# Routing bookkeeping on the vector engine split into parts and interleaved with the attention chunks and the tail, with the last half-tanh issued earlier on the scalar engine

A Trainium2 kernel in raw Bass, reviewed for correctness before it was run.

## The reference

~~~python
import numpy as np
import jax
import jax.numpy as jnp
def _softmax(x, axis=-1):
    return jax.nn.softmax(x, axis=axis)
def _gelu(x):
    return jax.nn.gelu(x, approximate=True)
def _silu(x):
    return jax.nn.silu(x)
def _sigmoid(x):
    return jax.nn.sigmoid(x)
def _layernorm(x, axis=-1, eps=1e-05):
    m = jnp.mean(x, axis=axis, keepdims=True)
    v = jnp.var(x, axis=axis, keepdims=True)
    return (x - m) / jnp.sqrt(v + eps)
def _scatter_add(tgt, idx, src, axis=0):
    return tgt.at[idx].add(src)
def _segment_sum(src, seg, n):
    return jax.ops.segment_sum(src, seg, n)
kernel_name = 'mk_seq_preln_d1_jaxref_r8_eb6b20'
def setup_inputs(seed: int=0):
    np.random.seed(seed)
    _w = jnp.asarray
    def _L0_attn_setup():
        import jax, jax.numpy as jnp
        import numpy as np
        EMB = 128
        HEADS = 16
        HEAD_DIM = EMB // HEADS
        ROPE_BASE = 10000.0
        def rotate_half(x):
            x1 = x[..., ::2]
            x2 = x[..., 1::2]
            return jnp.stack((-x2, x1), axis=-1).reshape(x.shape)
        def rope_cos_sin(seq_len, head_dim):
            inv_freq = 1.0 / ROPE_BASE ** (jnp.arange(0, head_dim, 2, dtype=jnp.float32) / head_dim)
            pos = jnp.arange(seq_len, dtype=jnp.float32)
            freqs = jnp.outer(pos, inv_freq)
            emb = jnp.concatenate([freqs, freqs], -1)
            return (jnp.cos(emb)[None, None], jnp.sin(emb)[None, None])
        key = jax.random.key(seed)
        ks = jax.random.split(key, 5)
        B, S = (2, 256)
        x = jax.random.normal(ks[0], (B, S, EMB), dtype=jnp.float32)
        scale = EMB ** (-0.5)
        Wq = jax.random.normal(ks[1], (EMB, EMB), dtype=jnp.float32) * scale
        Wk = jax.random.normal(ks[2], (EMB, EMB), dtype=jnp.float32) * scale
        Wv = jax.random.normal(ks[3], (EMB, EMB), dtype=jnp.float32) * scale
        Wo = jax.random.normal(ks[4], (EMB, EMB), dtype=jnp.float32) * scale
        return {'x': x, 'Wq': Wq, 'Wk': Wk, 'Wv': Wv, 'Wo': Wo}
    _L0_attn_in = _L0_attn_setup()
    def _L0_ffn_setup():
        import jax, jax.numpy as jnp
        import numpy as np
        E = 16
        H = 128
        F = 256
        TOP_K = 1
        B, S = (2, 128)
        key = jax.random.key(seed)
        ks = jax.random.split(key, 7)
        s = 0.02
        return {'hidden_states': jax.random.normal(ks[0], (B, S, H), jnp.float32), 'w_router': jax.random.normal(ks[1], (E, H), jnp.float32) * s, 'gate_up_proj': jax.random.normal(ks[2], (E, H, 2 * F), jnp.float32) * s, 'down_proj': jax.random.normal(ks[3], (E, F, H), jnp.float32) * s, 'w_gate': jax.random.normal(ks[4], (F, H), jnp.float32) * s, 'w_up': jax.random.normal(ks[5], (F, H), jnp.float32) * s, 'w_down': jax.random.normal(ks[6], (H, F), jnp.float32) * s}
    _L0_ffn_in = _L0_ffn_setup()
    _d = {'L0_attn_x': _L0_attn_in['x'], 'L0_attn_Wq': _L0_attn_in['Wq'], 'L0_attn_Wk': _L0_attn_in['Wk'], 'L0_attn_Wv': _L0_attn_in['Wv'], 'L0_attn_Wo': _L0_attn_in['Wo'], 'L0_ffn_w_router': _L0_ffn_in['w_router'], 'L0_ffn_gate_up_proj': _L0_ffn_in['gate_up_proj'], 'L0_ffn_down_proj': _L0_ffn_in['down_proj'], 'L0_ffn_w_gate': _L0_ffn_in['w_gate'], 'L0_ffn_w_up': _L0_ffn_in['w_up'], 'L0_ffn_w_down': _L0_ffn_in['w_down']}
    _x0 = _d['L0_attn_x']
    _d['L0_attn_x'] = jax.random.normal(jax.random.fold_in(jax.random.key(seed), 1), (4, 512, 128), dtype=_x0.dtype)
    del _x0
    return _d
def reference(L0_attn_x, L0_attn_Wq, L0_attn_Wk, L0_attn_Wv, L0_attn_Wo, L0_ffn_w_router, L0_ffn_gate_up_proj, L0_ffn_down_proj, L0_ffn_w_gate, L0_ffn_w_up, L0_ffn_w_down):
    def _L0_attn_ref(x, Wq, Wk, Wv, Wo):
        import jax, jax.numpy as jnp
        import numpy as np
        EMB = 128
        HEADS = 16
        HEAD_DIM = EMB // HEADS
        ROPE_BASE = 10000.0
        def rotate_half(x):
            x1 = x[..., ::2]
            x2 = x[..., 1::2]
            return jnp.stack((-x2, x1), axis=-1).reshape(x.shape)
        def rope_cos_sin(seq_len, head_dim):
            inv_freq = 1.0 / ROPE_BASE ** (jnp.arange(0, head_dim, 2, dtype=jnp.float32) / head_dim)
            pos = jnp.arange(seq_len, dtype=jnp.float32)
            freqs = jnp.outer(pos, inv_freq)
            emb = jnp.concatenate([freqs, freqs], -1)
            return (jnp.cos(emb)[None, None], jnp.sin(emb)[None, None])
        B, S, E = x.shape
        def shape_heads(t):
            return t.reshape(B, S, HEADS, HEAD_DIM).transpose(0, 2, 1, 3)
        q = shape_heads(x @ Wq.T)
        k = shape_heads(x @ Wk.T)
        v = shape_heads(x @ Wv.T)
        cos, sin = rope_cos_sin(S, HEAD_DIM)
        q = q * cos + rotate_half(q) * sin
        k = k * cos + rotate_half(k) * sin
        scale = HEAD_DIM ** (-0.5)
        scores = jnp.einsum('bhqd,bhkd->bhqk', q, k) * scale
        causal = jnp.triu(jnp.ones((S, S), dtype=bool), k=1)
        scores = jnp.where(causal, -jnp.inf, scores)
        attn = jax.nn.softmax(scores, axis=-1)
        out = jnp.einsum('bhqk,bhkd->bhqd', attn, v)
        out = out.transpose(0, 2, 1, 3).reshape(B, S, E)
        return out @ Wo.T
    def _L0_ffn_ref(hidden_states, w_router, gate_up_proj, down_proj, w_gate, w_up, w_down):
        import jax, jax.numpy as jnp
        import numpy as np
        E = 16
        H = 128
        F = 256
        TOP_K = 1
        B, S = (2, 128)
        b, s, h = hidden_states.shape
        x = hidden_states.reshape(-1, h)
        logits = x @ w_router.T
        _, top_idx = jax.lax.top_k(logits, TOP_K)
        mask = jax.nn.one_hot(top_idx, E, dtype=logits.dtype).sum(axis=1)
        scores = jax.nn.sigmoid(logits) * mask
        masked_inputs = scores.T[:, :, None] * x[None, :, :]
        gate_up = jnp.einsum('eth,ehf->etf', masked_inputs, gate_up_proj)
        gate, up = jnp.split(gate_up, 2, axis=-1)
        expert_out = jnp.einsum('etf,efh->eth', up * jax.nn.silu(gate), down_proj)
        shared = jax.nn.silu(x @ w_gate.T) * (x @ w_up.T) @ w_down.T
        out = shared + expert_out.sum(axis=0)
        return out.reshape(b, s, h)
    x = L0_attn_x
    x = x + _L0_attn_ref(_layernorm(x, axis=-1), L0_attn_Wq, L0_attn_Wk, L0_attn_Wv, L0_attn_Wo)
    x = x + _L0_ffn_ref(_layernorm(x, axis=-1), L0_ffn_w_router, L0_ffn_gate_up_proj, L0_ffn_down_proj, L0_ffn_w_gate, L0_ffn_w_up, L0_ffn_w_down)
    return x
_drawn_inputs = setup_inputs
def setup_inputs(seed=0):
    import zlib
    import numpy as np
    out = dict(_drawn_inputs(seed))
    spreads = {}
    factors = {'L0_ffn_w_router': 8.0,
     'L0_ffn_gate_up_proj': 8.0,
     'L0_ffn_down_proj': 8.0,
     'L0_ffn_w_gate': 6.964,
     'L0_ffn_w_up': 6.929,
     'L0_ffn_w_down': 6.897}
    for name, (base, spread) in spreads.items():
        noise = np.random.default_rng([zlib.crc32(name.encode()), seed]).standard_normal(out[name].shape)
        drawn = base * np.exp(spread * noise) if base else spread * noise
        out[name] = jnp.asarray(drawn.astype(out[name].dtype))
    for name, factor in factors.items():
        out[name] = (out[name] * factor).astype(out[name].dtype)
    return out
~~~

## The kernel before

This version passed the check below.

Parts that the change does not touch are left out, as marked.

~~~python
from contextlib import ExitStack
import concourse.bass as bass
from concourse import mybir
F32 = mybir.dt.float32
BF16 = mybir.dt.bfloat16
I32 = mybir.dt.int32
ALU = mybir.AluOpType
ACT = mybir.ActivationFunctionType
AX = mybir.AxisListType
P = 128
B, S, E = 4, 512, 128
H, D = 16, 8
NE, F = 16, 256
T = B * S // P
TB = S // P
HU = 4
UB = H // HU
U = B * UB
SCALE = float(D) ** -0.5
EPS = 1e-5
PARTS = 6
KS = PARTS * D
MROW = 64
KM = MROW + 3 * HU
VC = 32
NT = B * S // P + NE
ROW = 2 * E + 1
NOBODY = 1 << 20
RING = 8
YRING = 4
CHUNKS = [(3, h, 1) for h in range(4)] + [(2, h, 1) for h in range(4)] + [(1, 0, 2), (1, 2, 2), (0, 0, 4)]
NC = len(CHUNKS)
PT_OFF = [0, HU * 512, HU * (512 + 384), HU * (512 + 384 + 256)]
PT_LEN = HU * (512 + 384 + 256 + 128)
LAST_CHUNK = [3, 7, 9, 10]
def width(block):
    return P * (block + 1)
def extras(u):
    b, g = divmod(u, UB)
    out = []
    if 0 < u < U:
        out += [(1, "pv", (u - 1, 2)), (2, "pv", (u - 1, 3)), (4 if u % UB in (0, 3) else 5, "ott", u - 1)]
    if g == 0 and 0 < b < B:
        out += [(3, "v", b)]
    if u + 1 < U:
        out += [(4, "mt", u + 1)]
    if u < U:
        out += [(6, "pv", (u, 0)), (10, "pv", (u, 1))]
    if g == 2 and b + 2 < B:
        out += [(8, "xn1t", b + 2)]
    if g == 3 and b + 2 < B:
        out += [(at, "proj", (b + 2, i)) for i, at in enumerate((0, 2, 6, 8))]
    if g == 0 and b > 0:
        out += [(8, "attnt", b - 1), (10, "wo", b - 1)]
    if g == 1 and b > 0:
        out += [(7, "xn2t", b - 1), (9, "logits", b - 1)]
    if g == 2 and b > 0:
        out += [(3, "rank", b - 1)]
    return sorted(out, key=lambda x: x[0])
PROLOGUE = [("xn1t", 0), ("proj0", 0), ("xn1t", 1), ("v", 0)] + [("proj", (1, i)) for i in range(4)] + [("mt", 0)]
LAST = B - 1
TAIL = [("pv", (U - 1, 2)), ("pv", (U - 1, 3)), ("gate", (0, 0)), ("ott", U - 1), ("gate", (0, 1)),
        ("attnt", LAST), ("up", (0, 0)), ("wo", LAST), ("up", (0, 1)), ("gate", (1, 0)), ("gate", (1, 1)),
        ("norm2", LAST), ("down", 0), ("up", (1, 0)), ("xn2t", LAST), ("up", (1, 1)), ("logits", LAST),
        ("down", 1), ("gate", (2, 0)), ("rank", LAST), ("expert_rows", LAST), ("gate", (2, 1)), ("up", (2, 0)),
        ("up", (2, 1)), ("gate", (3, 0)), ("down", 2), ("gate", (3, 1)), ("up", (3, 0)), ("up", (3, 1)),
        ("down", 3)]
ORDER = PROLOGUE + [(t, a) for u in range(U) for _, t, a in extras(u)] + TAIL
P0_USES = [x for x in ORDER if x[0] in ("xn1t", "v", "mt", "attnt", "xn2t")]
P1_USES = [x for x in ORDER if x[0] in ("proj", "ott", "wo", "logits", "rank")]
def p0(task, arg):
    return P0_USES.index((task, arg))
def p1(task, arg):
    return P1_USES.index((task, arg))
def block_kernel(nc, x_in, w_att_in, w_router, w_gu, w_dn, w_sh, w_shd, rot_in, ident_in, ident_mask_in,
                 sel_in, rank_in, small_in, out):
    q_scr = nc.dram_tensor("q_scr", [2, KS, H, S], BF16)
    k_scr = nc.dram_tensor("k_scr", [2, KS, H, S], BF16)
    rows_scr = nc.dram_tensor("rows_scr", [NT * P, ROW], F32)
    x_dram = x_in.rearrange("b (t p) d -> b p t d", p=P)
    out_rows = out.rearrange("b s d -> (b s) d")
    with ExitStack() as ctx:
        def sb(name, shape, dt=F32):
            return ctx.enter_context(nc.sbuf_tensor(name, shape, dt))
        def sem(name):
            return ctx.enter_context(nc.semaphore(name))
        def bank(name):
            return ctx.enter_context(nc.psum_tensor(name, [P, 512], F32))
        qst = sb("qst", [P, H, S], BF16)
        kst = sb("kst", [P, H, S], BF16)
        pt = sb("pt", [P, 2, PT_LEN])
        wgu_sb = sb("wgu_sb", [P, NE, 2 * F])
        wdn_sb = sb("wdn_sb", [P, NE, 2, E])
        vaug = sb("vaug", [P, TB, H, VC])
        xn2t = sb("xn2t", [P, B * S])
        rows = sb("rows", [P, T, ROW])
        x = rows[:, :, E:2 * E]
# ... lines 98 to 114 left out
        rankc = sb("rankc", [P, 3 * P], BF16)
        small = sb("small", [P, 2 * NE + NE * NE + NT])
        ties = small[:, 0:NE]
        full = small[:, NE:2 * NE]
        upto = small[:, 2 * NE:2 * NE + NE * NE].rearrange("p (e f) -> p e f", f=NE)
        tile_row = small[0:1, 2 * NE + NE * NE:]
        mx = sb("mx", [P, 2, TB, HU])
        mres = sb("mres", [P, TB, HU])
# ... lines 123 to 135 left out
        sg4 = sb("sg4", [P, TB])
        onehot = sb("onehot", [P, T, NE], BF16)
        zrow = sb("zrow", [P, ROW])
        pair = sb("pair", [P, NE, NE])
        count = sb("count", [P, NE])
        tiles = sb("tiles", [P, NE])
        tiles_new = sb("tiles_new", [P, NE])
        added = sb("added", [P, NE])
        ends = sb("ends", [P, NE])
        end_row = sb("end_row", [P, 1])
# ... lines 146 to 242 left out
        def _(sp):
# ... lines 244 to 253 left out
            def send_parts(n):
# ... lines 255 to 258 left out
                for to, r0, c, rep in ((q_to, 0, 0, 3), (q_to, 3, 1, 2), (q_to, 5, 2, 1)):
                    sp.dma_start(to[:, r0:r0 + rep, :],
                                 parts[:, c:c + 1, :].broadcast_to([P, rep, S])).then_inc(parts_sent, 16)
                sp.wait_ge(split_ready, 2 * n + 2)
                for to, r0, c, n_c in ((k_to, 0, 3, 3), (k_to, 3, 3, 2), (k_to, 5, 3, 1)):
# ... lines 264 to 317 left out
            for k in range(YRING):
                sp.wait_ge(y_sent[k], 16 * (NT // YRING))
        @block.tensor
        def _(pe):
# ... lines 322 to 355 left out
            def task(name, arg):
# ... lines 357 to 359 left out
                if (name, arg) in P1_USES:
                    if p1(name, arg) > 0:
                        pe.wait_ge(p1_read, p1(name, arg))
                if name == "xn1t":
                    pe.wait_ge(xn1_ready, arg + 1)
# ... lines 365 to 371 left out
                elif name == "proj":
                    n, i = arg
                    pe.wait_ge(p0_read, p0("xn1t", n) + 1)
                    pe.matmul(p1_bank[:, :], w_att[:, i, :], xnt[:, n % 2, :], start=True,
                              stop=True).then_inc(p1_full, 1)
                elif name == "v":
                    for t in range(TB):
# ... lines 379 to 400 left out
                elif name == "ott":
                    pe.wait_ge(ot_read, arg + 1)
                    transposes(p1_bank, ots[:, :].rearrange("p (t q) -> p t q", t=TB)).then_inc(p1_full, 1)
                elif name == "attnt":
                    pe.wait_ge(norm_done, UB * (arg + 1))
                    transposes(p0_bank, attn).then_inc(p0_full, 1)
                elif name == "wo":
                    pe.wait_ge(p0_read, p0("attnt", arg) + 1)
                    for t in range(TB):
                        mm = pe.matmul(p1_bank[:, t * P:(t + 1) * P], attnt[:, t * P:(t + 1) * P],
                                       w_att[:, 5, :], start=True, stop=True)
                    mm.then_inc(p1_full, 1)
                elif name == "xn2t":
                    pe.wait_ge(xn2_ready, arg + 1)
# ... lines 415 to 425 left out
                elif name == "up":
# ... lines 427 to 431 left out
                    pe.matmul(b_bank[c][:, :], wsh_sb[:, F + c * P:F + (c + 1) * P],
                              xn2t[:, b * S:(b + 1) * S], start=True, stop=True).then_inc(up_full, 1)
                elif name == "down":
                    b = arg
# ... lines 436 to 443 left out
                elif name == "rank":
# ... lines 445 to 451 left out
                    for t in range(TB):
                        mm = pe.matmul(r[:, t + 1:TB + 1, :], ones, hot[:, t:t + 1, :].broadcast_to([P, TB - t, NE]),
                                       start=False, stop=(t == TB - 1), skip_group_check=True)
                    mm.then_inc(p1_full, 1)
                elif name == "logits":
                    pe.wait_ge(p0_read, p0("xn2t", arg) + 1)
                    pe.wait_ge(c_loaded, 48)
                    for t in range(TB):
                        c = arg * TB + t
                        mm = pe.matmul(p1_bank[:, t * NE:(t + 1) * NE], xn2t[:, c * P:(c + 1) * P],
                                       wr_sb[:, :], start=True, stop=True)
                    mm.then_inc(p1_full, 1)
            pe.wait_ge(ident_loaded, 16)
            for name, arg in PROLOGUE:
# ... lines 466 to 512 left out
            def tile_down(r, k, e, fill=False):
# ... lines 514 to 520 left out
                mm.then_inc(y_full, 1)
            pe.wait_ge(experts_ready, 1)
            pe.wait_ge(base_done, B)
            pe.wait_ge(p0_read, len(P0_USES))
            pe.wait_ge(p1_read, len(P1_USES))
            def slot(r, k, n=RING, end=False):
                if n >= 3 and not (end and k > 2):
# ... lines 528 to 530 left out
                if not end:
                    tile_transpose(r, k, n < 2)
                if n >= 1 and not (end and k > 0):
                    tile_up(r, k - 1, expert_of(k - 1), n < 3)
                if not end:
                    load_expert(r, k)
            for k in range(RING):
                slot(0, k, k)
            with pe.Fori(1, NT // RING) as r:
                for k in range(RING):
                    slot(r, k)
            for k in range(4):
                slot(NT // RING, k, end=True)
        @block.scalar
        def _(act):
            def exp_chunk(u, i):
                block_, h0, n = CHUNKS[i]
                w, c, kt = width(block_), NC * u + i, 3 - block_
                act.wait_ge(b_full, c + 1)
                if i == 0 and u >= 2:
                    act.wait_ge(pv_done, TB * (u - 1))
                off = PT_OFF[kt] + h0 * w
                nc.scalar.activation(pt[:, u % 2, off:off + n * w], b_bank[c % 3][:, 0:n * w], ACT.Exp,
                                     scale=SCALE).then_inc(b_read, 1)
            def task(name, arg):
                if name == "pv":
                    u, kt = arg
                    if kt == TB - 1:
                        act.wait_ge(pv_done, TB * (u + 1))
                        if u > 0:
                            act.wait_ge(p1_full, p1("ott", u - 1) + 1)
                        nc.scalar.copy(ots[:, :], ot_bank[:, :]).then_inc(ot_read, 1)
                    return
                if (name, arg) not in P0_USES:
                    return
                act.wait_ge(p0_full, p0(name, arg) + 1)
                if name == "xn1t":
# ... lines 568 to 580 left out
                elif name == "attnt":
                    nc.scalar.copy(attnt[:, :], p0_bank[:, :]).then_inc(p0_read, 1)
                elif name == "xn2t":
                    nc.scalar.copy(xn2t[:, arg * S:(arg + 1) * S], p0_bank[:, :]).then_inc(p0_read, 1)
            def half_tanh(b):
                act.wait_ge(mx4_ready, b + 1)
                if b > 0:
                    act.wait_ge(rows_ready, b)
                nc.scalar.activation(th[:, :], mx4[:, :], ACT.Tanh, scale=0.5).then_inc(tanh_ready, 1)
            for name, arg in PROLOGUE:
                task(name, arg)
            for u in range(U):
                b, g = divmod(u, UB)
                todo = extras(u)
                for i in range(NC):
                    exp_chunk(u, i)
                    for after, name, arg in todo:
                        if min(after + 1, NC - 1) == i:
                            task(name, arg)
                    if g == 2 and b > 0 and i == 2:
                        half_tanh(b - 1)
            for name, arg in TAIL:
                if name == "gate":
                    b, c = arg
                    act.wait_ge(gate_full, 2 * b + c + 1)
                    if b > 0:
                        act.wait_ge(sh_mul, 2 * (b - 1) + c + 1)
                    nc.scalar.activation(shg[:, c, :], a_bank[c][:, :], ACT.Silu).then_inc(sh_silu, 1)
                elif name == "rank":
                    half_tanh(arg)
                else:
                    task(name, arg)
            def tile_xt(r, k, fill=False):
                act.wait_ge(xt_full, r * RING + (k + 1))
                if not fill:
                    act.wait_ge(h_full, r * RING + (k - 1))
                nc.scalar.copy(xt[:, k % 2, :], [p0_bank, p1_bank][k % 2][:, 0:P]).then_inc(xt_ready, 1)
            def tile_silu(r, k, fill=False):
                act.wait_ge(h_full, r * RING + (k + 1))
                if not fill:
                    act.wait_ge(hh_ready, r * RING + (k - 1))
                nc.scalar.activation(sg[:, k % 2, :], a_bank[k % 2][:, 0:F], ACT.Silu).then_inc(silu_ready, 1)
            def tile_ht(r, k, fill=False):
                act.wait_ge(ht_full, r * RING + (k + 1))
                if not fill:
                    act.wait_ge(y_full, r * RING + (k - 1))
                nc.scalar.copy(ht[:, k % 2, :, :],
                               b_bank[k % 2][:, 0:F].rearrange("p (c n) -> p c n", c=2)).then_inc(ht_ready, 1)
            def slot(r, k, n=RING, end=False):
                if n >= 2 and not (end and k > 1):
                    tile_silu(r, k - 2, n < 4)
                if n >= 3 and not (end and k > 2):
                    tile_ht(r, k - 3, n < 5)
                if not end:
                    tile_xt(r, k, n < 2)
            for k in range(RING):
                slot(0, k, k)
            with act.Fori(1, NT // RING) as r:
                for k in range(RING):
                    slot(r, k)
            for k in range(3):
                slot(NT // RING, k, end=True)
        @block.vector
        def _(dve):
            marks = [0]
            def mark(ins):
                marks[0] += 1
                ins.then_inc(v_chain, 1)
                return marks[0]
            def after(n):
                dve.wait_ge(v_chain, n)
            def link(ins):
                after(mark(ins))
            def reduce_chunk(u, i):
                block_, h0, n = CHUNKS[i]
                w, c = width(block_), NC * u + i
                dve.wait_ge(a_full, c + 1)
                nc.vector.tensor_reduce(mx[:, u % 2, block_, h0:h0 + n],
                                        a_bank[c % 2][:, 0:n * w].rearrange("p (j w) -> p j w", j=n),
                                        AX.X, ALU.max).then_inc(a_read, 1)
            split_mark = [0]
            def split_maxima(u, i):
                m = mx[:, u % 2, :, :]
                if i > 0:
                    after(split_mark[0])
                if i == 0:
                    dve.wait_ge(a_read, NC * (u + 1))
                    if u > 0:
                        dve.wait_ge(p0_full, p0("mt", u - 1) + 1)
                    ins = nc.vector.tensor_scalar(mparts[:, :, 0, :], m, -1.0, None, ALU.mult)
                elif i == 1:
                    ins = nc.vector.scalar_tensor_tensor(out=mres[:, :, :], in0=m, scalar=-1.0,
                                                         in1=mparts[:, :, 0, :], op0=ALU.mult, op1=ALU.subtract)
                elif i == 2:
                    ins = nc.vector.tensor_copy(mparts[:, :, 1, :], mres[:, :, :])
                else:
                    nc.vector.tensor_tensor(mparts[:, :, 2, :], mres[:, :, :], mparts[:, :, 1, :],
                                            ALU.subtract).then_inc(mparts_ready, 1)
                    return
                split_mark[0] = mark(ins)
            ln_count = [0]
            def ln_stats(n, which):
# ... lines 683 to 686 left out
                for t in range(TB):
                    m = mark(nc.vector.bn_stats(stats[:, t, :], x[:, n * TB + t, :]))
                after(m)
                for t in range(TB):
                    m = mark(nc.vector.bn_aggr(mv[:, k % 2, t, :], stats[:, t, :]))
                after(m)
                nc.vector.tensor_scalar(var[:, k % 2, :], mv[:, k % 2, :, 1], EPS, None, ALU.add).then_inc(var_ready, 1)
            def ln_apply(n, which, k=None):
                k = ln_count[0] - 1 if k is None else k
                dve.wait_ge(rstd_ready, k + 1)
                to, ready = (xn1, xn1_ready) if which == 0 else (xn2, xn2_ready)
                if n > 0:
                    if which == 0:
                        dve.wait_ge(p0_full, p0("xn1t", n - 1) + 1)
                    else:
                        dve.wait_ge(rows_ready, n)
                for t in range(TB):
                    ins = nc.vector.tensor_scalar(to[:, t, :], x[:, n * TB + t, :], mv[:, k % 2, t, 0:1],
                                                  rstd[:, k % 2, t:t + 1], ALU.subtract, ALU.mult)
                ins.then_inc(ready, 1)
            def rope(n, i):
                qk, part = divmod(i, 2)
                dve.wait_ge(p1_full, p1("proj", (n, i)) + 1)
                if n > 0 and part == 0:
                    dve.wait_ge(split_ready, 2 * n)
                nc.vector.tensor_tensor((t1, t2)[part][:, qk, :], p1_bank[:, :], rot_sb[:, part, :],
                                        ALU.mult).then_inc(p1_read, 1)
            def rope0(i):
                qk, part = divmod(i, 2)
                dve.wait_ge(proj0_full, i + 1)
                nc.vector.tensor_tensor((t1, t2)[part][:, qk, :], proj0_bank[i][:, :], rot_sb[:, part, :],
                                        ALU.mult).then_inc(proj0_read, 1)
            def split0(qk, i):
                a, r = t1[:, qk, :], t2[:, qk, :]
                c = 3 * qk
                if i == 0:
                    dve.wait_ge(proj0_read, 2 * qk + 2)
                    ins = nc.vector.tensor_tensor(a, a, r, ALU.add)
                else:
                    after(split0_mark[qk])
                    if i == 1:
                        ins = nc.vector.tensor_copy(parts[:, c, :], a)
                    elif i == 2:
                        ins = nc.vector.tensor_tensor(r, a, parts[:, c, :], ALU.subtract)
                    elif i == 3:
                        ins = nc.vector.tensor_copy(parts[:, c + 1, :], r)
                    else:
                        nc.vector.tensor_tensor(parts[:, c + 2, :], r, parts[:, c + 1, :],
                                                ALU.subtract).then_inc(split_ready, 1)
                        return
                split0_mark[qk] = mark(ins)
            split0_mark = [0, 0]
            def normalise(u):
                b, g = divmod(u, UB)
                dve.wait_ge(p1_full, p1("ott", u) + 1)
                v = p1_bank[:, :].rearrange("p (t j c) -> p t j c", t=TB, c=VC)
                link(nc.vector.reciprocal(rc[:, :, :], v[:, :, :, D]))
                if g == 0 and b > 0:
                    dve.wait_ge(p0_full, p0("attnt", b - 1) + 1)
                nc.vector.tensor_tensor(
                    attn[:, :, g * HU * D:(g + 1) * HU * D].rearrange("p t (j d) -> p t j d", d=D),
                    v[:, :, :, 0:D], rc[:, :, :].unsqueeze(3).broadcast_to([P, TB, HU, D]),
                    ALU.mult).then_inc(norm_done, 1)
                dve.wait_ge(norm_done, u + 1)
                dve.sem_inc(p1_read, 1)
            def residual(b):
                dve.wait_ge(p1_full, p1("wo", b) + 1)
                xs = x[:, b * TB:(b + 1) * TB, :]
                nc.vector.tensor_tensor(xs, xs, p1_bank[:, :].rearrange("p (t e) -> p t e", e=E),
                                        ALU.add).then_inc(p1_read, 1)
                dve.wait_ge(p1_read, p1("wo", b) + 1)
                ln_stats(b, 1)
            def route(b):
                dve.wait_ge(p1_full, p1("logits", b) + 1)
                dve.wait_ge(c_loaded, 48)
                nc.vector.tensor_copy(lg[:, :, :], p1_bank[:, 0:TB * NE].rearrange("p (t e) -> p t e", e=NE)
                                      ).then_inc(p1_read, 1)
                dve.wait_ge(p1_read, p1("logits", b) + 1)
                if b > 0:
                    dve.wait_ge(tanh_ready, b)
                nc.vector.tensor_reduce(mx4[:, :], lg[:, :, :], AX.X, ALU.max).then_inc(mx4_ready, 1)
                dve.wait_ge(mx4_ready, b + 1)
                link(nc.vector.tensor_tensor(eq[:, :, :], lg[:, :, :],
                                             mx4[:, :].unsqueeze(2).broadcast_to([P, TB, NE]), ALU.is_equal))
                link(nc.vector.tensor_tensor(eq[:, :, :], eq[:, :, :],
                                             ties.unsqueeze(1).broadcast_to([P, TB, NE]), ALU.mult))
                link(nc.vector.tensor_reduce(c4[:, :], eq[:, :, :], AX.X, ALU.max))
                nc.vector.tensor_tensor(onehot[:, b * TB:(b + 1) * TB, :], eq[:, :, :],
                                        c4[:, :].unsqueeze(2).broadcast_to([P, TB, NE]),
                                        ALU.is_equal).then_inc(onehot_ready, 1)
            def place(b):
                dve.wait_ge(p1_full, p1("rank", b) + 1)
                r = p1_bank[:, 0:(TB + 1) * NE].rearrange("p (t e) -> p t e", e=NE)
                bc = lambda v: v[:, :].unsqueeze(1).broadcast_to([P, TB, NE])
                if b == 0:
                    dve.wait_ge(books_cleared, 6)
                nc.vector.tensor_tensor(rk[:, :, :], r[:, 0:TB, :], bc(start), ALU.add)
                nc.vector.tensor_tensor(past[:, :, :], r[:, 0:TB, :], bc(room), ALU.is_ge)
                nc.vector.tensor_tensor(count[:, :], r[:, TB, :], count[:, :], ALU.add).then_inc(p1_read, 1)
                dve.wait_ge(p1_read, p1("rank", b) + 1)
                link(nc.vector.tensor_tensor(pair[:, :, :], count[:, :].unsqueeze(2).broadcast_to([P, NE, NE]),
                                             full.unsqueeze(1).broadcast_to([P, NE, NE]), ALU.is_gt))
                link(nc.vector.tensor_reduce(tiles_new[:, :], pair[:, :, :], AX.X, ALU.add))
                link(nc.vector.tensor_tensor(added[:, :], tiles_new[:, :], tiles[:, :], ALU.subtract))
                link(nc.vector.tensor_tensor(pair[:, :, :], added[:, :].unsqueeze(1).broadcast_to([P, NE, NE]),
                                             upto, ALU.mult))
                link(nc.vector.tensor_reduce(ends[:, :], pair[:, :, :], AX.X, ALU.add))
                link(nc.vector.tensor_scalar(ends[:, :], ends[:, :], end_row[:, 0:1], None, ALU.add))
                link(nc.vector.scalar_tensor_tensor(out=shift_new[:, :], in0=tiles_new[:, :], scalar=-float(P),
                                                    in1=ends[:, :], op0=ALU.mult, op1=ALU.add))
                link(nc.vector.tensor_tensor(dshift[:, :], shift_new[:, :], shift[:, :], ALU.subtract))
                link(nc.vector.tensor_tensor(past[:, :, :], past[:, :, :], bc(dshift), ALU.mult))
                link(nc.vector.tensor_tensor(rk[:, :, :], rk[:, :, :], past[:, :, :], ALU.add))
                link(nc.vector.tensor_tensor(rk[:, :, :], rk[:, :, :], onehot[:, b * TB:(b + 1) * TB, :], ALU.mult))
                link(nc.vector.tensor_reduce(posf[:, :], rk[:, :, :], AX.X, ALU.add))
                nc.vector.tensor_copy(posi[:, b * TB:(b + 1) * TB], posf[:, :]).then_inc(pos_ready, 1)
                link(nc.vector.tensor_tensor(cmpt[:, :, :], ends[0:1, :].unsqueeze(1).broadcast_to([1, NT, NE]),
                                             tile_row.unsqueeze(2).broadcast_to([1, NT, NE]), ALU.is_le))
                link(nc.vector.tensor_reduce(exps[:, :] if b else expf[:, :], cmpt[:, :, :], AX.X, ALU.add))
                if b > 0:
                    link(nc.vector.tensor_tensor(expf[:, :], expf[:, :], exps[:, :], ALU.add))
                if b == LAST:
                    link(nc.vector.tensor_copy(expi[:, :], expf[:, :]))
                    nc.vector.tensor_scalar(expi[:, :], expi[:, :], NE - 1, None,
                                            ALU.bitwise_and).then_inc(experts_ready, 1)
                    return
                nc.vector.tensor_copy(end_row[:, :], ends[:, NE - 1:NE])
                nc.vector.tensor_copy(tiles[:, :], tiles_new[:, :])
                link(nc.vector.tensor_scalar(grown[:, :], added[:, :], 0.0, None, ALU.is_gt))
                link(nc.vector.tensor_tensor(grown[:, :], grown[:, :], dshift[:, :], ALU.mult))
                link(nc.vector.tensor_tensor(shift[:, :], shift[:, :], grown[:, :], ALU.add))
                nc.vector.tensor_tensor(start[:, :], count[:, :], shift[:, :], ALU.add)
                link(nc.vector.scalar_tensor_tensor(out=room[:, :], in0=tiles_new[:, :], scalar=float(P),
                                                    in1=count[:, :], op0=ALU.mult, op1=ALU.subtract))
            def expert_rows(b):
                dve.wait_ge(tanh_ready, b + 1)
                link(nc.vector.tensor_scalar(sg4[:, :], th[:, :], 0.5, 0.5, ALU.mult, ALU.add))
                if b == 0:
                    dve.wait_ge(ids_done, 1)
                nc.vector.tensor_tensor(rows[:, b * TB:(b + 1) * TB, 0:E], xn2[:, :, :],
                                        sg4[:, :].unsqueeze(2).broadcast_to([P, TB, E]),
                                        ALU.mult).then_inc(rows_ready, 1)
            nc.vector.memset(half[:, :], -0.5).then_inc(half_done, 1)
            for book in (count, tiles, shift, room, start, end_row):
                nc.vector.memset(book[:, :], 0.0).then_inc(books_cleared, 1)
            nc.vector.memset(vaug[:, :, :, :], 0.0).then_inc(vones_done, 1)
            ln_stats(0, 0)
            ln_stats(1, 0)
            ln_apply(0, 0, 0)
            dve.wait_ge(vones_done, 1)
            nc.vector.memset(vaug[:, :, :, D], 1.0).then_inc(vones_done, 1)
            ln_apply(1, 0, 1)
            dve.wait_ge(rot_loaded, 16)
            rope0(0)
            rope0(1)
            for i in range(3):
                split0(0, i)
            rope0(2)
# ... lines 845 to 852 left out
                reduce_chunk(0, i)
            for i in range(4):
                split_maxima(0, i)
            for i in range(NC):
                reduce_chunk(1, i)
            for u in range(U):
                b, g = divmod(u, UB)
                todo = extras(u)
                for i in range(NC):
                    if u + 2 < U:
                        reduce_chunk(u + 2, i)
                    if u + 1 < U and i < 4:
                        split_maxima(u + 1, i)
                    for at, name, arg in todo:
                        if min(at + 1, NC - 1) != i:
                            continue
                        if name == "proj":
                            rope(*arg)
                        elif name == "ott":
                            normalise(arg)
                        elif name == "wo":
                            residual(arg)
                        elif name == "logits":
                            route(arg)
                        elif name == "rank":
                            place(arg)
                    if g == 1 and b > 0 and i == 2:
                        ln_apply(b - 1, 1)
                    if g == 2 and b > 0 and i == 5:
                        expert_rows(b - 1)
                    if g == 1 and b + 2 < B and i == 8:
                        ln_stats(b + 2, 0)
                    if g == 2 and b + 2 < B and i == 1:
                        ln_apply(b + 2, 0)
            for name, arg in TAIL:
                if name == "ott":
                    normalise(arg)
                elif name == "wo":
                    residual(arg)
                elif name == "norm2":
                    ln_apply(arg, 1)
                elif name == "logits":
                    route(arg)
                elif name == "rank":
                    place(arg)
                elif name == "expert_rows":
                    expert_rows(arg)
                elif name == "up":
                    b, c = arg
                    dve.wait_ge(sh_silu, 2 * b + c + 1)
                    dve.wait_ge(up_full, 2 * b + c + 1)
                    if b > 1:
                        dve.wait_ge(down_full, b - 1)
                    nc.vector.tensor_tensor(shh[:, b % 2, c, :], b_bank[c][:, :], shg[:, c, :],
                                            ALU.mult).then_inc(sh_mul, 1)
                elif name == "down":
                    b = arg
                    dve.wait_ge(down_full, b + 1)
                    xs = x[:, b * TB:(b + 1) * TB, :]
                    nc.vector.tensor_tensor(xs, xs, b_bank[2][:, :].rearrange("p (t e) -> p t e", e=E),
                                            ALU.add).then_inc(base_done, 1)
            def tile_mul(r, k, fill=False):
                dve.wait_ge(silu_ready, r * RING + (k + 1))
                if not fill:
                    dve.wait_ge(ht_full, r * RING + (k - 1))
                nc.vector.tensor_tensor(hh[:, k % 2, :], a_bank[k % 2][:, F:2 * F], sg[:, k % 2, :],
                                        ALU.mult).then_inc(hh_ready, 1)
            def tile_y(r, k, fill=False):
                dve.wait_ge(y_full, r * RING + (k + 1))
                if not fill:
                    dve.wait_ge(y_sent[k % YRING], 16 * (r * (RING // YRING) + k // YRING))
                nc.vector.tensor_tensor(yt[:, k % YRING, :], [b_bank[2], ot_bank][k % 2][:, 0:E],
                                        xin[:, k % RING, E:2 * E], ALU.add).then_inc(y_ready, 1)
            def slot(r, k, n=RING, end=False):
                if n >= 2 and not (end and k > 1):
                    tile_mul(r, k - 2, n < 4)
                if n >= 4:
                    tile_y(r, k - 4, n < 4 + YRING and r == 0)
            for k in range(RING):
                slot(0, k, k)
            with dve.Fori(1, NT // RING) as r:
                for k in range(RING):
                    slot(r, k)
            for k in range(4):
                slot(NT // RING, k, end=True)
        @block.gpsimd
        def _(pool):
# ... lines 940 to 947 left out
            def split(n, qk, i):
                a, r = t1[:, qk, :], t2[:, qk, :]
                c = 3 * qk
                if i == 0:
                    pool.wait_ge(p1_read, p1("proj", (n, 2 * qk + 1)) + 1)
                else:
                    pool.wait_ge(split_step, step[0])
                if i == 0:
                    ins = nc.gpsimd.tensor_tensor(a, a, r, ALU.add)
                elif i == 1:
                    pool.wait_ge(parts_sent, 96 * n)
                    ins = nc.gpsimd.tensor_copy(parts[:, c, :], a)
                elif i == 2:
                    ins = nc.gpsimd.tensor_tensor(r, a, parts[:, c, :], ALU.subtract)
                elif i == 3:
                    ins = nc.gpsimd.tensor_copy(parts[:, c + 1, :], r)
                else:
                    nc.gpsimd.tensor_tensor(parts[:, c + 2, :], r, parts[:, c + 1, :],
                                            ALU.subtract).then_inc(split_ready, 1)
                    return
                ins.then_inc(split_step, 1)
                step[0] += 1
            def select(u, kt):
# ... lines 971 to 1011 left out
            for t in range(T):
                if t % TB == 0:
                    pool.wait_ge(rows_ready, t // TB + 1)
                    pool.wait_ge(pos_ready, t // TB + 1)
                    pool.wait_ge(base_done, t // TB + 1)
                nc.gpsimd.indirect_dma_start(rows_scr.ap(), bass.IndirectOffsetOnAxis(ap=posi[:, t:t + 1], axis=0),
# ... lines 1018 to 1052 left out
def kernel(L0_attn_x, L0_attn_Wq, L0_attn_Wk, L0_attn_Wv, L0_attn_Wo, L0_ffn_w_router, L0_ffn_gate_up_proj,
# ... lines 1054 to 1073 left out
    args = [nc.dram_tensor(k, v.shape, mybir.dt.from_np(v.dtype), kind="ExternalInput").ap()
            for k, v in arrays.items()]
    out = nc.dram_tensor("out", (B, S, E), F32, kind="ExternalOutput").ap()
# ... lines 1077 to 1080 left out
~~~

## The change

The per-block bookkeeping `place(b)` was one long chain of dependent small VectorE operations that held up the attention work queued behind it. It becomes fourteen parts: seven in the group-2 unit and seven in the group-3 unit, one per chunk, with parts 2 to 13 each waiting on the last mark left by an earlier part. For the last block, parts 0 to 10 are spread through `TAIL` among the shared-expert steps. `half_tanh(LAST)` moves to just after the `xn2t` copy, so `expert_rows(LAST)` can run before the bookkeeping.

~~~diff
--- before.py
+++ after.py
@@ -61,11 +61,12 @@
 LAST = B - 1
 TAIL = [("pv", (U - 1, 2)), ("pv", (U - 1, 3)), ("gate", (0, 0)), ("ott", U - 1), ("gate", (0, 1)),
         ("attnt", LAST), ("up", (0, 0)), ("wo", LAST), ("up", (0, 1)), ("gate", (1, 0)), ("gate", (1, 1)),
         ("norm2", LAST), ("down", 0), ("up", (1, 0)), ("xn2t", LAST), ("up", (1, 1)), ("logits", LAST),
-        ("down", 1), ("gate", (2, 0)), ("rank", LAST), ("expert_rows", LAST), ("gate", (2, 1)), ("up", (2, 0)),
-        ("up", (2, 1)), ("gate", (3, 0)), ("down", 2), ("gate", (3, 1)), ("up", (3, 0)), ("up", (3, 1)),
-        ("down", 3)]
+        ("down", 1), ("gate", (2, 0)), ("rank", LAST), ("gate", (2, 1)), ("expert_rows", LAST),
+        ("place", (0, 1, 2)), ("up", (2, 0)), ("place", (3, 4, 5)), ("up", (2, 1)), ("place", (6, 7)),
+        ("gate", (3, 0)), ("down", 2), ("gate", (3, 1)), ("place", (8,)), ("up", (3, 0)), ("up", (3, 1)),
+        ("place", (9,)), ("down", 3), ("place", (10,))]
 ORDER = PROLOGUE + [(t, a) for u in range(U) for _, t, a in extras(u)] + TAIL
 P0_USES = [x for x in ORDER if x[0] in ("xn1t", "v", "mt", "attnt", "xn2t")]
 P1_USES = [x for x in ORDER if x[0] in ("proj", "ott", "wo", "logits", "rank")]
 def p0(task, arg):
@@ -605,12 +606,12 @@
                     act.wait_ge(gate_full, 2 * b + c + 1)
                     if b > 0:
                         act.wait_ge(sh_mul, 2 * (b - 1) + c + 1)
                     nc.scalar.activation(shg[:, c, :], a_bank[c][:, :], ACT.Silu).then_inc(sh_silu, 1)
-                elif name == "rank":
-                    half_tanh(arg)
                 else:
                     task(name, arg)
+                    if name == "xn2t":
+                        half_tanh(arg)
             def tile_xt(r, k, fill=False):
                 act.wait_ge(xt_full, r * RING + (k + 1))
                 if not fill:
                     act.wait_ge(h_full, r * RING + (k - 1))
@@ -773,52 +774,76 @@
                 link(nc.vector.tensor_reduce(c4[:, :], eq[:, :, :], AX.X, ALU.max))
                 nc.vector.tensor_tensor(onehot[:, b * TB:(b + 1) * TB, :], eq[:, :, :],
                                         c4[:, :].unsqueeze(2).broadcast_to([P, TB, NE]),
                                         ALU.is_equal).then_inc(onehot_ready, 1)
-            def place(b):
-                dve.wait_ge(p1_full, p1("rank", b) + 1)
-                r = p1_bank[:, 0:(TB + 1) * NE].rearrange("p (t e) -> p t e", e=NE)
-                bc = lambda v: v[:, :].unsqueeze(1).broadcast_to([P, TB, NE])
-                if b == 0:
-                    dve.wait_ge(books_cleared, 6)
-                nc.vector.tensor_tensor(rk[:, :, :], r[:, 0:TB, :], bc(start), ALU.add)
-                nc.vector.tensor_tensor(past[:, :, :], r[:, 0:TB, :], bc(room), ALU.is_ge)
-                nc.vector.tensor_tensor(count[:, :], r[:, TB, :], count[:, :], ALU.add).then_inc(p1_read, 1)
-                dve.wait_ge(p1_read, p1("rank", b) + 1)
-                link(nc.vector.tensor_tensor(pair[:, :, :], count[:, :].unsqueeze(2).broadcast_to([P, NE, NE]),
-                                             full.unsqueeze(1).broadcast_to([P, NE, NE]), ALU.is_gt))
-                link(nc.vector.tensor_reduce(tiles_new[:, :], pair[:, :, :], AX.X, ALU.add))
-                link(nc.vector.tensor_tensor(added[:, :], tiles_new[:, :], tiles[:, :], ALU.subtract))
-                link(nc.vector.tensor_tensor(pair[:, :, :], added[:, :].unsqueeze(1).broadcast_to([P, NE, NE]),
-                                             upto, ALU.mult))
-                link(nc.vector.tensor_reduce(ends[:, :], pair[:, :, :], AX.X, ALU.add))
-                link(nc.vector.tensor_scalar(ends[:, :], ends[:, :], end_row[:, 0:1], None, ALU.add))
-                link(nc.vector.scalar_tensor_tensor(out=shift_new[:, :], in0=tiles_new[:, :], scalar=-float(P),
-                                                    in1=ends[:, :], op0=ALU.mult, op1=ALU.add))
-                link(nc.vector.tensor_tensor(dshift[:, :], shift_new[:, :], shift[:, :], ALU.subtract))
-                link(nc.vector.tensor_tensor(past[:, :, :], past[:, :, :], bc(dshift), ALU.mult))
-                link(nc.vector.tensor_tensor(rk[:, :, :], rk[:, :, :], past[:, :, :], ALU.add))
-                link(nc.vector.tensor_tensor(rk[:, :, :], rk[:, :, :], onehot[:, b * TB:(b + 1) * TB, :], ALU.mult))
-                link(nc.vector.tensor_reduce(posf[:, :], rk[:, :, :], AX.X, ALU.add))
-                nc.vector.tensor_copy(posi[:, b * TB:(b + 1) * TB], posf[:, :]).then_inc(pos_ready, 1)
-                link(nc.vector.tensor_tensor(cmpt[:, :, :], ends[0:1, :].unsqueeze(1).broadcast_to([1, NT, NE]),
-                                             tile_row.unsqueeze(2).broadcast_to([1, NT, NE]), ALU.is_le))
-                link(nc.vector.tensor_reduce(exps[:, :] if b else expf[:, :], cmpt[:, :, :], AX.X, ALU.add))
-                if b > 0:
-                    link(nc.vector.tensor_tensor(expf[:, :], expf[:, :], exps[:, :], ALU.add))
-                if b == LAST:
-                    link(nc.vector.tensor_copy(expi[:, :], expf[:, :]))
-                    nc.vector.tensor_scalar(expi[:, :], expi[:, :], NE - 1, None,
-                                            ALU.bitwise_and).then_inc(experts_ready, 1)
+            place_mark = [0]
+            def place(b, part):
+                def over_tiles(v):
+                    return v[:, :].unsqueeze(1).broadcast_to([P, TB, NE])
+                if part == 0:
+                    dve.wait_ge(p1_full, p1("rank", b) + 1)
+                    if b == 0:
+                        dve.wait_ge(books_cleared, 6)
+                    r = p1_bank[:, 0:(TB + 1) * NE].rearrange("p (t e) -> p t e", e=NE)
+                    nc.vector.tensor_tensor(rk[:, :, :], r[:, 0:TB, :], over_tiles(start), ALU.add)
+                    nc.vector.tensor_tensor(past[:, :, :], r[:, 0:TB, :], over_tiles(room), ALU.is_ge)
+                    nc.vector.tensor_tensor(count[:, :], r[:, TB, :], count[:, :], ALU.add).then_inc(p1_read, 1)
                     return
-                nc.vector.tensor_copy(end_row[:, :], ends[:, NE - 1:NE])
-                nc.vector.tensor_copy(tiles[:, :], tiles_new[:, :])
-                link(nc.vector.tensor_scalar(grown[:, :], added[:, :], 0.0, None, ALU.is_gt))
-                link(nc.vector.tensor_tensor(grown[:, :], grown[:, :], dshift[:, :], ALU.mult))
-                link(nc.vector.tensor_tensor(shift[:, :], shift[:, :], grown[:, :], ALU.add))
-                nc.vector.tensor_tensor(start[:, :], count[:, :], shift[:, :], ALU.add)
-                link(nc.vector.scalar_tensor_tensor(out=room[:, :], in0=tiles_new[:, :], scalar=float(P),
-                                                    in1=count[:, :], op0=ALU.mult, op1=ALU.subtract))
+                if part == 1:
+                    dve.wait_ge(p1_read, p1("rank", b) + 1)
+                    ins = nc.vector.tensor_tensor(pair[:, :, :], count[:, :].unsqueeze(2).broadcast_to([P, NE, NE]),
+                                                  full.unsqueeze(1).broadcast_to([P, NE, NE]), ALU.is_gt)
+                else:
+                    after(place_mark[0])
+                if part == 2:
+                    ins = nc.vector.tensor_reduce(tiles_new[:, :], pair[:, :, :], AX.X, ALU.add)
+                elif part == 3:
+                    link(nc.vector.tensor_tensor(added[:, :], tiles_new[:, :], tiles[:, :], ALU.subtract))
+                    ins = nc.vector.tensor_tensor(pair[:, :, :], added[:, :].unsqueeze(1).broadcast_to([P, NE, NE]),
+                                                  upto, ALU.mult)
+                elif part == 4:
+                    ins = nc.vector.tensor_reduce(ends[:, :], pair[:, :, :], AX.X, ALU.add)
+                elif part == 5:
+                    link(nc.vector.tensor_scalar(ends[:, :], ends[:, :], end_row[:, 0:1], None, ALU.add))
+                    ins = nc.vector.scalar_tensor_tensor(out=shift_new[:, :], in0=tiles_new[:, :], scalar=-float(P),
+                                                         in1=ends[:, :], op0=ALU.mult, op1=ALU.add)
+                elif part == 6:
+                    link(nc.vector.tensor_tensor(dshift[:, :], shift_new[:, :], shift[:, :], ALU.subtract))
+                    ins = nc.vector.tensor_tensor(past[:, :, :], past[:, :, :], over_tiles(dshift), ALU.mult)
+                elif part == 7:
+                    link(nc.vector.tensor_tensor(rk[:, :, :], rk[:, :, :], past[:, :, :], ALU.add))
+                    ins = nc.vector.tensor_tensor(rk[:, :, :], rk[:, :, :], onehot[:, b * TB:(b + 1) * TB, :],
+                                                  ALU.mult)
+                elif part == 8:
+                    link(nc.vector.tensor_reduce(posf[:, :], rk[:, :, :], AX.X, ALU.add))
+                    nc.vector.tensor_copy(posi[:, b * TB:(b + 1) * TB], posf[:, :]).then_inc(pos_ready, 1)
+                    return
+                elif part == 9:
+                    ins = nc.vector.tensor_tensor(cmpt[:, :, :], ends[0:1, :].unsqueeze(1).broadcast_to([1, NT, NE]),
+                                                  tile_row.unsqueeze(2).broadcast_to([1, NT, NE]), ALU.is_le)
+                elif part == 10:
+                    ins = nc.vector.tensor_reduce(exps[:, :] if b else expf[:, :], cmpt[:, :, :], AX.X, ALU.add)
+                    if b > 0:
+                        link(ins)
+                        ins = nc.vector.tensor_tensor(expf[:, :], expf[:, :], exps[:, :], ALU.add)
+                    if b == LAST:
+                        link(ins)
+                        link(nc.vector.tensor_copy(expi[:, :], expf[:, :]))
+                        nc.vector.tensor_scalar(expi[:, :], expi[:, :], NE - 1, None,
+                                                ALU.bitwise_and).then_inc(experts_ready, 1)
+                        return
+                elif part == 11:
+                    nc.vector.tensor_copy(end_row[:, :], ends[:, NE - 1:NE])
+                    nc.vector.tensor_copy(tiles[:, :], tiles_new[:, :])
+                    ins = nc.vector.tensor_scalar(grown[:, :], added[:, :], 0.0, None, ALU.is_gt)
+                elif part == 12:
+                    link(nc.vector.tensor_tensor(grown[:, :], grown[:, :], dshift[:, :], ALU.mult))
+                    ins = nc.vector.tensor_tensor(shift[:, :], shift[:, :], grown[:, :], ALU.add)
+                elif part == 13:
+                    nc.vector.tensor_tensor(start[:, :], count[:, :], shift[:, :], ALU.add)
+                    ins = nc.vector.scalar_tensor_tensor(out=room[:, :], in0=tiles_new[:, :], scalar=float(P),
+                                                         in1=count[:, :], op0=ALU.mult, op1=ALU.subtract)
+                place_mark[0] = mark(ins)
             def expert_rows(b):
                 dve.wait_ge(tanh_ready, b + 1)
                 link(nc.vector.tensor_scalar(sg4[:, :], th[:, :], 0.5, 0.5, ALU.mult, ALU.add))
                 if b == 0:
@@ -873,12 +898,14 @@
                         elif name == "wo":
                             residual(arg)
                         elif name == "logits":
                             route(arg)
-                        elif name == "rank":
-                            place(arg)
                     if g == 1 and b > 0 and i == 2:
                         ln_apply(b - 1, 1)
+                    if g == 2 and b > 0 and i >= 4:
+                        place(b - 1, i - 4)
+                    if g == 3 and b > 0 and i < 7:
+                        place(b - 1, i + 7)
                     if g == 2 and b > 0 and i == 5:
                         expert_rows(b - 1)
                     if g == 1 and b + 2 < B and i == 8:
                         ln_stats(b + 2, 0)
@@ -892,10 +919,11 @@
                 elif name == "norm2":
                     ln_apply(arg, 1)
                 elif name == "logits":
                     route(arg)
-                elif name == "rank":
-                    place(arg)
+                elif name == "place":
+                    for part in arg:
+                        place(LAST, part)
                 elif name == "expert_rows":
                     expert_rows(arg)
                 elif name == "up":
                     b, c = arg
~~~

## The check

The check is the build for the chip, then a run in the instruction-level simulator with its race detector on. The run must end, and the outputs must be finite and agree with the reference within bounds. The ways it can end:

A. it passes
B. a data race: two accesses to the same memory (SBUF, PSUM or DRAM) that nothing orders, a PSUM bank conflict among them
C. a semaphore race: a wait that different increments can meet, or an increment or clear that is not ordered with a wait and can change what the wait sees
D. deadlock or hang: instructions wait on each other for ever, whether the build finds the cycle, the simulator stops, or the run times out
E. NaN or inf turns up in an output or on the way
F. wrong values: finite, but they differ from the reference by more than the check allows
G. a read of memory that was never written or still holds another tile's data, or an access out of bounds
H. the build refuses the kernel: no space, an operand or instruction that the hardware rules do not allow, or a check of the builder such as low-precision accumulation
I. the chip stops the program with an error

## The review, before the run

**Coverage of the parts.** With `NC = 11`, `g == 2 and b > 0 and i >= 4` gives `place(b - 1, 0..6)`. `g == 3 and b > 0 and i < 7` gives parts 7 to 13. Blocks 0, 1 and 2 therefore get all fourteen parts. The tail runs 0 to 10 for `LAST`, and part 10 returns after `experts_ready`, as the old code did. Nothing is skipped or repeated.

**p1 bank.** In a group-2 unit PE issues `rank` at 3 and `ott` at 5. DVE part 0 runs at i=4 and `normalise` at i=6. Only part 0 reads `p1_bank`, and its `count` instruction increments `p1_read`. Part 1 at i=5 waits `p1_read >= p1("rank", b) + 1`. No other `p1_read` increment falls between the two: `proj` exists only for g=3, and `mt` is not a p1 use. The order of increments still matches `P1_USES`.

**Same-engine RAW.** The Trainium skill's VectorE page says program order alone does not make a same-engine read-after-write safe, so each edge needs a wait.
- 1→2 `pair`, 2→3 `tiles_new`, 3→4 `pair`, 4→5 `ends` and 5→6 `shift_new` are each covered by `after(place_mark[0])`.
- 6→7 `past`, 7→8 `rk`, 9→10 `cmpt`, 11→12 `grown` and 12→13 `shift` are covered the same way.
- Edges inside a part use `link`.
- Part 8 returns without updating the mark. Part 9 then waits on part 7's mark, which is enough because it reads `ends` from part 5.
- In part 10 each `ins` is marked exactly once on every path: b=0, 0<b<LAST, and LAST.

**Across blocks (least trusted place).** Part 13 marks `room` but no longer waits on it, and the next part 0 reads `start` and `room` with only a `p1_full` wait. Part 13 runs at u=4b+7, i=6, for block b's books. The next part 0 is at u=4b+10, i=4, or in the tail. Between them `split_maxima` parts 1 to 3 wait on later `v_chain` values. Before the tail's part 0, `normalise`, `ln_stats` and `route` link on later marks. `v_chain` is incremented only by this in-order engine, so part 13 has finished. The same waits cover `end_row`, `tiles` and the rewrite of `count`.

**Interleaved code.** The other DVE work between parts touches `mx`, `mparts`, `mres`, `t1`/`t2`, `rc`, `attn`, `sg4`, `rows`, `shh` and `x`, among others, none of it bookkeeping state. `onehot` slice b, read in part 7, is not rewritten by a later `route`. Its write is ordered through `rank` and `p1_full`.

**Moved tanh: deadlock check.** ACT copies `xn2t(LAST)` and increments `p0_read` before `half_tanh(LAST)` waits `mx4_ready >= 4`.
- That needs DVE to pass `up (1,1)`, hence `sh_silu >= 4`. ACT has already done gates (0,0) to (1,1).
- PE `logits` needs `p0_read` for `xn2t` and `p1_read` for `wo`. Neither depends on later ACT work.
- `rows_ready >= 3` comes from main-loop `expert_rows`. `route(3)` waits `tanh_ready >= 3`, which comes from u=14.
- No cycle appears. `expert_rows(LAST)` then finds `tanh_ready = 4`, and `xn2` is already ordered by `route`'s links.

**Downstream.** Pool waits on `pos_ready`, `rows_ready` and `base_done` per block. PE waits `experts_ready` only after its tail. DVE needs nothing from that scatter before reaching part 10, so the late `experts_ready` only delays PE.

**Task names.** `place` entries carry tuples. ACT returns at `not in P0_USES`, and the p0/p1 lists filter by name. PE already passes over `norm2` and `expert_rows`. The DVE loop no longer acts on `rank`, as intended.

**Numerics, shapes, build.** The expressions and access patterns are the same and `over_tiles` replaces `bc`. There are 19 marks per non-last block with b>0, as before. `books_cleared >= 6` is still awaited before first use.

**Remaining doubt.** Some scratch allocations and PE waits are not shown. An alias between bookkeeping scratch and expert-phase buffers would matter now that part 10 ends so late.

A 0.91, B 0.03, C 0.01, D 0.02, E 0.003, F 0.015, G 0.005, H 0.005, I 0.002

Forecast: A.

## The result

The version passed the check.

## Which parts matter

Each of these was run through the same check:

- the change without its part at lines 65 to 67 (from `("down", 1), ("gate", (2, 0)), ("rank", LAST), ("expert_rows", LAST), `) of the kernel before: deadlocked ("DeadlockException: Deadlock detected! / simulate(): machine quiescent with 10 timeline(s) still parked — deadlock: /   core 0 I-2231: parked on SemWait { wait: SyncWait { sync_type: semaphore, id: 151, ant_name: Some("experts_ready"), wait_mode: sem_ge_imm, wait_value: Some(1), wait_reg: None }, receive_overhead_ns: 12 }")
- the change without its part at lines 609 to 613 (from `elif name == "rank":`) of the kernel before: passed the check

## Why

**Every part is emitted once.** `NC` is 11. `if g == 2 and b > 0 and i >= 4:` calls `place(b - 1, i - 4)`, which is parts 0 to 6. `if g == 3 and b > 0 and i < 7:` calls `place(b - 1, i + 7)`, which is parts 7 to 13. Blocks 0 to 2 are covered there. For the last block the tuples in `TAIL` add up to 0 to 10, and part 10 ends with `.then_inc(experts_ready, 1)`.

The first run with a part left out shows that the `TAIL` entries are required. With the old list, no `place` entry exists and the vector loop no longer acts on `rank`, so part 10 is never emitted for `LAST`. PE stands at `pe.wait_ge(experts_ready, 1)` after its tail. The increment it needs would belong in the vector engine's tail, before the expert loop, and is absent. The message reports a wait for 1 on `experts_ready`, with 10 timelines parked. It does not name the engine. By reading, `p1_read` and `pos_ready` would also each be one short.

**PSUM bank `p1_bank`.** Only part 0 reads the rank result. Its third instruction carries `.then_inc(p1_read, 1)`, and part 1 begins with `dve.wait_ge(p1_read, p1("rank", b) + 1)`. In a group-2 unit `rank` is at 3 and `ott` at 5, so part 0 runs at i=4 and `normalise` at i=6. PE's `ott` waits for all earlier bank reads, the rank read included. Had part 0 been placed after `normalise`, the vector engine would have waited in `normalise` for `ott`, with the `p1_read` increment that `ott` needs further down its own stream. That would be a deadlock (not run).

**Values carried from part to part.** Parts 2 to 13 start with `after(place_mark[0])`, and steps inside a part use `link` where one reads the other. Part 8 returns without updating `place_mark`. Part 9 then waits on part 7's mark, which is enough because `ends` was last written in part 5. Dropping the `after` would leave reads such as `tiles_new` in part 3 with no wait of their own (not run). The Trainium skill's page "VectorE: DVE Perf Modes" says that program order alone does not make such a read safe.

**Values carried from block to block.** Part 13 no longer waits on its write of `room`. The next part 0 reads `start` and `room` after a wait on `p1_full` only. For block b the write is in unit 4b+7 at i=6. For blocks 0 and 1 the next read is in unit 4b+10 at i=4. The `split_maxima` steps of the units between wait on later `v_chain` counts. For block 2 the next read is in the tail, after the links in `normalise` and `route`. The detector accepted this order.

**The earlier tanh.** ACT copies `xn2t(LAST)` and increments `p0_read` before `half_tanh` waits for `mx4_ready`. PE's `logits` waits for that copy, for the bank reads up to `wo` and for `c_loaded`. The vector engine's earlier `up` steps need four `sh_silu` increments, which ACT has already given. No cycle forms. The run without this part also passed, so correctness does not depend on the move.

**Not settled.** No run isolates the split of `place` itself, its waits, or the two main-loop conditions. No timing is shown, so neither the split nor the tanh move is shown to be faster.

## On a chip

A simulator pass does not show that the interleaving gains time: the Trainium skill's page "SBUF — State Buffer" says a VectorE instruction with two SBUF inputs contends with a GpSimd instruction that reads SBUF, and many `place` steps have two such inputs, while the `split` steps on GpSimd read SBUF; how far the two overlap is not shown. That the carried books are safe on silicon rests on the code's `v_chain` waits; no chip run is shown.

## The review in hindsight

The forecast of A was right. One step that had to be right was the coverage count: parts 0 to 6, then 7 to 13, then 0 to 10 in the tail, followed by the check that nothing is skipped or repeated. The run with the old `TAIL` bears out the tail part of it, since the missing `experts_ready` increment stops the machine.

The review also chose its least trusted place well. It saw that part 13 no longer waits on `room`, and it counted the units to the next part 0 instead of relying on program order, naming the later `v_chain` waits in between. Its tanh check found no cycle, which agrees with the pass. The run that keeps the old tanh position passes too, so the move is not needed for correctness; the check was still needed, because a wait moved earlier in a stream can deadlock. No real flaw shows in the argument.

## What to carry to other kernels

When a straight chain is cut into parts called from a schedule, list the parts each trip emits and check that the one holding the final semaphore increment is emitted in the tail as well; here the run with the old tail list deadlocked on `experts_ready`. For each value that crosses from one part to the next, name the wait that covers it, because the VectorE page says same-engine order is not enough. Where the last wait of a chain is dropped, find a later wait on the same in-order counter before the next read.
